# A change to a kernel

A Trainium2 kernel in raw Bass for eight cores. Each change is traced through the code before it is run; then its result is given, and at the end why.

## The inputs

From the reference program:

~~~python
kernel_name = 'mk_seq_preln_d1_jaxref_1024_f5beac'
def setup_inputs(seed: int = 0):
    np.random.seed(seed)
    _w = jnp.asarray
    def _L0_attn_setup():
        import jax, jax.numpy as jnp
        import numpy as np
        HEADS = 16
        key = jax.random.key(seed)
        k0, k1, k2, k3 = jax.random.split(key, 4)
        B, S, E, D = (4, 2048, 1024, 64)
        return {'x': jax.random.normal(k0, (B, S, E), dtype=jnp.float32), 'Wq': jax.random.normal(k1, (E, D), dtype=jnp.float32) * E ** (-0.5), 'Wk': jax.random.normal(k2, (E, D), dtype=jnp.float32) * E ** (-0.5), 'Wv': jax.random.normal(k3, (E, D), dtype=jnp.float32) * E ** (-0.5)}
    _L0_attn_in = _L0_attn_setup()
    def _L0_ffn_setup():
        import jax, jax.numpy as jnp
        import numpy as np
        DIM = 1024
        def _reference_tuple_inner(x, W_r, W_k, W_v, mu_r, mu_k):
            B, T, C = x.shape
            x_prev = jnp.concatenate([jnp.zeros((B, 1, C), x.dtype), x[:, :-1, :]], axis=1)
            xr = mu_r * x + (1.0 - mu_r) * x_prev
            xk = mu_k * x + (1.0 - mu_k) * x_prev
            r = jax.nn.sigmoid(jnp.einsum('btc,dc->btd', xr, W_r))
            k = jnp.einsum('btc,dc->btd', xk, W_k)
            k_act = jnp.square(jax.nn.relu(k))
            out = r * jnp.einsum('btc,dc->btd', k_act, W_v)
            new_state = x[:, -1, :]
            return (out, new_state)
        key = jax.random.key(seed)
        ks = jax.random.split(key, 6)
        B, T, C = (8, 2048, DIM)
        x = jax.random.normal(ks[0], (B, T, C), dtype=jnp.float32)
        s = 1.0 / np.sqrt(C)
        W_r = jax.random.uniform(ks[1], (C, C), jnp.float32, -s, s)
        W_k = jax.random.uniform(ks[2], (C, C), jnp.float32, -s, s)
        W_v = jax.random.uniform(ks[3], (C, C), jnp.float32, -s, s)
        mu_r = jax.random.uniform(ks[4], (C,), jnp.float32)
        mu_k = jax.random.uniform(ks[5], (C,), jnp.float32)
        return {'x': x, 'W_r': W_r, 'W_k': W_k, 'W_v': W_v, 'mu_r': mu_r, 'mu_k': mu_k}
    _L0_ffn_in = _L0_ffn_setup()
    _d = {
        "L0_attn_x": _L0_attn_in["x"],
        "L0_attn_Wq": _L0_attn_in["Wq"],
        "L0_attn_Wk": _L0_attn_in["Wk"],
        "L0_attn_Wv": _L0_attn_in["Wv"],
        "L0_ffn_W_r": _L0_ffn_in["W_r"],
        "L0_ffn_W_k": _L0_ffn_in["W_k"],
        "L0_ffn_W_v": _L0_ffn_in["W_v"],
        "L0_ffn_mu_r": _L0_ffn_in["mu_r"],
        "L0_ffn_mu_k": _L0_ffn_in["mu_k"],
    }
    _x0 = _d["L0_attn_x"]
    _d["L0_attn_x"] = jax.random.normal(jax.random.fold_in(jax.random.key(seed), 1), (4, 4096, 1024), dtype=_x0.dtype)
    del _x0
    return _d
~~~

## The kernel

This version passes the check below. Parts that the changes do not touch are left out, as marked.

~~~python
import numpy as np
from contextlib import ExitStack
import concourse.bass as bass
import concourse.mybir as mybir
from concourse.bass_utils import run_bass_kernel_spmd
F32 = mybir.dt.float32
BF16 = mybir.dt.bfloat16
AF = mybir.ActivationFunctionType
ALU = mybir.AluOpType
AX = mybir.AxisListType
S = 4096
C = 1024
D = 64
CT = 8
KT = 32
TT = 32
TOWN = 16
EPS = 1e-5
RC = 1.0 / C
NPT = 16
NA = 8
NF2 = 20
FBLK = [1, 2, 3, 0]
LN2SEQ = [3] + list(range(4, 16)) + [0, 1, 2]
_PROGRAM_CACHE = {}
def unit_order():
    groups = [[], [], [], [], [], [], [], []]
    for kt in range(4):
        for n in range(4):
            groups[n].append((kt, 512 * n, 512))
    for kt in range(4, 8):
        groups[1].append((kt, 0, 1024))
    for kt in range(8, 12):
        groups[2].append((kt, 0, 1024))
    for kt in range(4, 12):
        groups[3].append((kt, 1024, 1024))
    for kt in range(12, 16):
        for i0 in (0, 1024):
            groups[3].append((kt, i0, 1024))
    for kt in range(16, 20):
        for i0 in (0, 1024):
            groups[4].append((kt, i0, 1024))
    for kt in range(16):
        groups[5].append((kt, 2048, 1024))
    for kt in range(16):
        groups[7].append((kt, 3072, 1024))
    for kt in range(16, 20):
        for i0 in (2048, 3072):
            groups[7].append((kt, i0, 1024))
    for kt in range(20, 32):
# ... lines 51 to 53 left out
def build_program():
    nc = bass.Bass("TRN2", target_bir_lowering=False)
    x_in = nc.dram_tensor("x_in", [S, C], F32, kind="ExternalInput").ap()
    wqk_in = nc.dram_tensor("wqk_in", [128, 8 * 128], F32, kind="ExternalInput").ap()
    wv_in = nc.dram_tensor("wv_in", [128, 8 * D], F32, kind="ExternalInput").ap()
    wr_in = nc.dram_tensor("wr_in", [128, 8 * C], F32, kind="ExternalInput").ap()
    wk_in = nc.dram_tensor("wk_in", [128, 8 * C], F32, kind="ExternalInput").ap()
    wv2_in = nc.dram_tensor("wv2_in", [128, 8 * C], F32, kind="ExternalInput").ap()
    mu_in = nc.dram_tensor("mu_in", [128, 16], F32, kind="ExternalInput").ap()
    xh_in = nc.dram_tensor("xh_in", [128, 8], F32, kind="ExternalInput").ap()
    hmask_in = nc.dram_tensor("hmask_in", [128, 1], F32, kind="ExternalInput").ap()
    idsw_in = nc.dram_tensor("idsw_in", [128, 256], F32, kind="ExternalInput").ap()
    y_out = nc.dram_tensor("y_out", [2048, C], F32, kind="ExternalOutput").ap()
    groups = unit_order()
    units = [u for g in groups for u in g]
    NU = len(units)
# ... lines 70 to 93 left out
    with ctx:
        idsw = e(nc.sbuf_tensor("idsw", [128, 256], BF16))
        identf = e(nc.sbuf_tensor("identf", [128, 128], F32))
        mu = e(nc.sbuf_tensor("mu", [128, 16], F32))
        hmask = e(nc.sbuf_tensor("hmask", [128, 1], F32))
        xh = e(nc.sbuf_tensor("xh", [128, 8], F32))
        onesf = e(nc.sbuf_tensor("onesf", [128, 128], F32))
        mhalf = e(nc.sbuf_tensor("mhalf", [128, 2], F32))
        dumb = e(nc.sbuf_tensor("dumb", [128, 4], F32))
        bnst = e(nc.sbuf_tensor("bnst", [128, 4, 12], F32))
        ag = e(nc.sbuf_tensor("ag", [128, TT, 2], F32))
        nmean = e(nc.sbuf_tensor("nmean", [128, TT], F32))
        vpe = e(nc.sbuf_tensor("vpe", [128, TT], F32))
        rstd = e(nc.sbuf_tensor("rstd", [128, TT], F32))
        so = e(nc.sbuf_tensor("so", [128, TOWN], F32))
        sp = e(nc.sbuf_tensor("sp", [128, TOWN], F32))
        mo = e(nc.sbuf_tensor("mo", [128, TOWN], F32))
        mean2 = e(nc.sbuf_tensor("mean2", [128, TOWN], F32))
        nmean2 = e(nc.sbuf_tensor("nmean2", [128, TOWN], F32))
        sm2 = e(nc.sbuf_tensor("sm2", [128, TOWN], F32))
        var2 = e(nc.sbuf_tensor("var2", [128, TOWN], F32))
        vpe2 = e(nc.sbuf_tensor("vpe2", [128, TOWN], F32))
        rstd2 = e(nc.sbuf_tensor("rstd2", [128, TOWN], F32))
        nmr2 = e(nc.sbuf_tensor("nmr2", [128, TOWN], F32))
        negm = e(nc.sbuf_tensor("negm", [128, KT], F32))
        ellp = e(nc.sbuf_tensor("ellp", [128, KT * 8], F32))
        ell = e(nc.sbuf_tensor("ell", [128, KT], F32))
        rell = e(nc.sbuf_tensor("rell", [128, KT], F32))
        hx = e(nc.sbuf_tensor("hx", [128, 16], F32))
        hs = e(nc.sbuf_tensor("hs", [128, 8], F32))
        hz = e(nc.sbuf_tensor("hz", [128, 8], F32))
        junkL = e(nc.sbuf_tensor("junkL", [128, 3, 1024 + KT], BF16))
        vs = e(nc.sbuf_tensor("vs", [128, KT * D], BF16))
        def opens(cms):
            return [cm.__enter__() for cm in cms]
        def closes(cms):
            for cm in reversed(cms):
                cm.__exit__(None, None, None)
        wqk_cm = [nc.sbuf_tensor("wqk", [128, 8, 128], BF16),
                  nc.sbuf_tensor("wv", [128, 8, D], BF16)]
        wqk, wv = opens(wqk_cm)
        closes(wqk_cm)
        xf_cm = [nc.sbuf_tensor("xf", [128, TOWN, D], F32)]
        xf, = [e(cm) for cm in xf_cm]
        p0_cm = [nc.sbuf_tensor("P0", [128, 16, 2048], BF16)]
        P0, = opens(p0_cm)
        closes(p0_cm)
        x1_cm = [nc.sbuf_tensor("x1", [128, TOWN, C], F32)]
        x1, = [e(cm) for cm in x1_cm]
        r1a_cm = [nc.sbuf_tensor("xst", [128, 8, C], F32),
                  nc.sbuf_tensor("zst", [128, 8, C], BF16),
                  nc.sbuf_tensor("zT", [128, 2, 8, 1024], BF16)]
        xst, zst, zT = opens(r1a_cm)
        closes(r1a_cm)
        r1b_cm = [nc.sbuf_tensor("wr", [128, 8, C], BF16),
                  nc.sbuf_tensor("wk", [128, 8, C], BF16),
                  nc.sbuf_tensor("wv2", [128, 8, C], BF16),
                  nc.sbuf_tensor("z1T", [128, 8, 1040], BF16),
                  nc.sbuf_tensor("xr", [128, 8, 512], BF16),
                  nc.sbuf_tensor("z1", [128, 2, C], BF16),
                  nc.sbuf_tensor("z1k", [128, C], BF16),
                  nc.sbuf_tensor("fill1", [128, 448], F32)]
        wr, wk, wv2, z1T, xr, z1, z1k, _f1 = [e(cm) for cm in r1b_cm]
        r2a_cm = [nc.sbuf_tensor("qk1", [128, S], BF16),
                  nc.sbuf_tensor("qk2", [128, S], BF16),
                  nc.sbuf_tensor("Prot", [128, 4, 2048], BF16),
                  nc.sbuf_tensor("junk", [128, 3, 1024], BF16),
                  nc.sbuf_tensor("vT", [128, 2, 512], BF16),
                  nc.sbuf_tensor("v_sb", [128, 4, 2, 4, D], BF16)]
        qk1, qk2, Prot, junk, vT, v_sb = opens(r2a_cm)
        closes(r2a_cm)
        r2b_cm = [nc.sbuf_tensor("dxk", [128, 2, 8, 512], BF16),
                  nc.sbuf_tensor("rr", [128, 4, C], BF16),
                  nc.sbuf_tensor("ka", [128, 8, 512], BF16),
                  nc.sbuf_tensor("tmp", [128, C], F32),
                  nc.sbuf_tensor("out_tok", [128, TOWN, D], F32),
                  nc.sbuf_tensor("rl", [128, 2, 1024], BF16)]
        dxk, rr, ka, tmp, out_tok, rl = [e(cm) for cm in r2b_cm]
        outT = tmp
        w8 = tmp[:, 0:512].rearrange("p (a d) -> p a d", d=D)
        F = [e(nc.psum_tensor(f"F{i}", [128, 1024], F32)) for i in range(2)]
        tx_cm = [nc.psum_tensor(f"tx{i}", [128, 8, 128], BF16) for i in range(2)]
        tx = opens(tx_cm)
        closes(tx_cm)
        F.append(e(nc.psum_tensor("F2", [128, 1024], F32)))
        tb_cm = [nc.psum_tensor(f"tb{i}", [128, 8, 128], BF16) for i in range(2)]
        tb = opens(tb_cm)
        closes(tb_cm)
        tf_cm = [nc.psum_tensor(f"tf{i}", [128, 512], F32) for i in range(2)]
        tf = opens(tf_cm)
        closes(tf_cm)
        acc = e(nc.psum_tensor("acc", [128, 1024], F32))
        sem = lambda name: e(nc.semaphore(name))
        D_ID = sem("D_ID")
        D_WQK = sem("D_WQK")
        D_WV = sem("D_WV")
        D_C = sem("D_C")
        D_X = [sem(f"D_X{s}") for s in range(8)]
        D_ZT = [sem(f"D_ZT{s}") for s in range(8)]
        D_R = [sem(f"D_R{t}") for t in range(TOWN)]
        D_WR = sem("D_WR")
        D_WK = sem("D_WK")
        D_WV2 = sem("D_WV2")
        D_T2 = [sem(f"D_T2{i}") for i in range(2)]
        D_Y = sem("D_Y")
        V_C = sem("V_C")
        V_ST = sem("V_ST")
        G_ST = sem("G_ST")
        G_Z = sem("G_Z")
        P_T = sem("P_T")
        A_T = sem("A_T")
        V_T = sem("V_T")
        P_QK = sem("P_QK")
        V_QK = sem("V_QK")
        P_SW = sem("P_SW")
        V_SW = sem("V_SW")
        P_V = sem("P_V")
        V_V = sem("V_V")
        P_VT = sem("P_VT")
        V_VT = sem("V_VT")
        P_MX = sem("P_MX")
        V_MX = sem("V_MX")
        P_S = sem("P_S")
        A_EXP = sem("A_EXP")
        V_VS = sem("V_VS")
        P_O = sem("P_O")
        A_OT = sem("A_OT")
        V_OT = sem("V_OT")
        P_OTT = sem("P_OTT")
        A_TOK = sem("A_TOK")
        V_XF = sem("V_XF")
        V_X1 = sem("V_X1")
        V_ST2 = sem("V_ST2")
        R_ST2 = sem("R_ST2")
        V_NM = sem("V_NM")
        A_SD = sem("A_SD")
        A_Z1 = sem("A_Z1")
        P_T2 = sem("P_T2")
        A_T2 = sem("A_T2")
        G_C0 = sem("G_C0")
        V_D = sem("V_D")
        V_XR = sem("V_XR")
        V_XK = sem("V_XK")
        P_R = sem("P_R")
        A_SIG = sem("A_SIG")
        P_K = sem("P_K")
        A_RL = sem("A_RL")
        A_KA = sem("A_KA")
        P_F = sem("P_F")
        V_TMP = sem("V_TMP")
        V_Y = sem("V_Y")
        P_H = sem("P_H")
        V_H = sem("V_H")
        G_H = sem("G_H")
        block = e(nc.Block())
        def own_p(kt):
            return P0[:, kt, :] if kt < 16 else Prot[:, kt % 4, :]
        zt_n = lambda i: 16 * ((i - NPT) // 8 + 1)
        def vkt(kt):
            return v_sb[:, kt // 8, (kt // 4) % 2, kt % 4, :]
        c_blk = lambda q: 16 + 512 * (FBLK[q] % 2)
        xr_n = lambda q, j: min(j + 1, 3) if q == 0 else 2 * q + 2 + j // 2
        LN2GRP = [(3, 8), (8, 16), (0, 3)]
        ln2_grp = lambda t_: 0 if 3 <= t_ < 8 else 1 if t_ >= 8 else 2
        x1_n = lambda q, j: 2 + 4 * q + j
        NP2 = 5
        t2_n = lambda s: 16 * ((s - NP2) // 2 + 1)
        @block.sync
        def _(sy):
            def load_x(i):
                if i >= 8:
                    sy.wait_ge(G_Z, i - 7)
                sy.dma_start(out=xst[:, i % 8, :],
                             in_=x_in[i * 128:(i + 1) * 128, :]).then_inc(D_X[i % 8], 16)
            for i in range(8):
                load_x(i)
            sy.dma_start(out=identf[:, :], in_=idsw_in[:, 0:128]).then_inc(D_C, 16)
            sy.dma_start(out=mu[:, :], in_=mu_in).then_inc(D_C, 16)
            sy.dma_start(out=hmask[:, :], in_=hmask_in).then_inc(D_C, 16)
            sy.dma_start(out=xh[:, :], in_=xh_in).then_inc(D_C, 16)
            for i in range(TT):
                if i >= NPT:
                    sc = i // 8
                    sy.wait_ge(G_Z, i + 1)
                    if i % 8 == 0 and sc >= 2:
                        sy.wait_ge(P_QK, 2 * (sc - 2) + 2)
                        sy.wait_ge(P_V, 2 * (sc - 2) + 2)
                    sy.dma_start_transpose(
                        out=zT[:, sc % 2, :, (i % 8) * 128:(i % 8 + 1) * 128],
                        in_=zst[:, i % 8, :]).then_inc(D_ZT[i % 8], 16)
                if i + 8 < TT:
                    load_x(i + 8)
            for t_ in range(TOWN):
                sy.wait_ge(P_O, 4 * (t_ + 1))
                sy.dma_start(out=x1[:, t_, :],
                             in_=x_in[t_ * 128:(t_ + 1) * 128, :]).then_inc(D_R[t_], 16)
            for q in range(4):
                if q < 3:
                    for j in range(4):
                        s = x1_n(q + 1, j) - 1
                        t_ = LN2SEQ[s] if s < 16 else 3
                        c0 = 16 + 128 * (t_ % 8)
                        if s < 16:
                            sy.wait_ge(A_Z1, s + 1)
                        else:
                            sy.wait_ge(D_T2[s % 2], t2_n(s - 2))
                        sy.wait_ge(V_XK, q)
                        sy.dma_start_transpose(
                            out=z1T[:, :, c0:c0 + 128],
                            in_=z1[:, s % 2, :] if s < 16 else z1k[:, :]
                            ).then_inc(D_T2[s % 2], 16)
                for j in range(4):
                    t_ = 4 * FBLK[q] + j
                    for h in range(2 if 4 * q + j == 15 else 1):
                        cs = slice(512 * h, 512 * h + 512) if 4 * q + j == 15 else slice(0, C)
                        sy.wait_ge(V_Y, 4 * q + j + 1 + h)
                        sy.dma_start(out=y_out[t_ * 128:(t_ + 1) * 128, cs],
                                     in_=x1[:, t_, cs]).then_inc(D_Y, 16)
            sy.wait_ge(D_Y, 16 * (TOWN + 1))
        @block.gpsimd
        def _(g):
# ... lines 315 to 318 left out
            g.wait_ge(V_C, 2)
            def scale(a, w, n):
                g.wait_ge(V_ST, 3 * (a + w))
                g.tensor_scalar(nmean[:, a:a + w], ag[:, a:a + w, 0], -1.0, None,
                                ALU.mult).then_inc(G_ST, 1)
                g.tensor_scalar(vpe[:, a:a + w], ag[:, a:a + w, 1], EPS, None,
                                ALU.add).then_inc(G_ST, 1)
                g.wait_ge(G_ST, 3 * n + 2)
                g.tensor_tensor(rstd[:, a:a + w], vpe[:, a:a + w],
                                bass.AP(mhalf, 0, [[2, 128], [0, w]]),
                                ALU.pow).then_inc(G_ST, 1)
                g.wait_ge(G_ST, 3 * n + 3)
            def apply(i):
                if NPT <= i - 8:
                    g.wait_ge(D_ZT[i % 8], zt_n(i - 8))
                elif i >= 8:
                    g.wait_ge(P_T, i - 7)
                g.tensor_scalar(zst[:, i % 8, :], xst[:, i % 8, :],
                                nmean[:, i:i + 1], rstd[:, i:i + 1],
                                ALU.add, ALU.mult).then_inc(G_Z, 1)
            for h in range(8):
                scale(2 * h, 2, h)
                apply(2 * h)
                apply(2 * h + 1)
                if h == 1:
                    g.dma_start(out=wv[:, :, :].rearrange("p a b -> p (a b)"),
                                in_=wv_in).then_inc(D_WV, 16)
            for n in range(4, 8):
                scale(4 * n, 4, n + 4)
                for i in range(4 * n, 4 * n + 4):
                    apply(i)
            g.wait_ge(G_Z, TT)
            for i in range(TT - 8, TT):
                g.wait_ge(D_ZT[i % 8], zt_n(i))
            g.dma_start(out=wr[:, :, :].rearrange("p a b -> p (a b)"),
                        in_=wr_in).then_inc(D_WR, 16)
            g.dma_start(out=wk[:, :, :].rearrange("p a b -> p (a b)"),
                        in_=wk_in).then_inc(D_WK, 16)
            g.dma_start(out=wv2[:, :, :].rearrange("p a b -> p (a b)"),
                        in_=wv2_in).then_inc(D_WV2, 16)
            for i in (1, 2):
                a, b = LN2GRP[i]
                g.wait_ge(V_ST2, 11 * i + 11)
                g.wait_ge(R_ST2, i)
                g.tensor_tensor(rstd2[:, a:b], vpe2[:, a:b],
                                bass.AP(mhalf, 0, [[2, 128], [0, b - a]]),
                                ALU.pow).then_inc(R_ST2, 1)
            g.wait_ge(A_T2, 5)
            g.wait_ge(V_XK, 1)
            g.tensor_copy(z1T[:, :, 15:16], z1T[:, :, 1039:1040]).then_inc(G_C0, 1)
            g.wait_ge(V_H, 7)
            g.tensor_tensor(hs[:, 4:5], hs[:, 3:4], mhalf[:, 0:1], ALU.pow).then_inc(G_H, 1)
        @block.vector
        def _(v):
            v.memset(mhalf[:, :], -0.5).then_inc(V_C, 1)
            v.memset(onesf[:, :], 1.0).then_inc(V_C, 1)
            v.memset(dumb[:, :], 0.0).then_inc(V_C, 1)
            def stats_a(i):
                v.wait_ge(D_X[i % 8], 16 * (i // 8 + 1))
                v.bn_stats(bnst[:, i % 4, 0:6], xst[:, i % 8, 0:512]).then_inc(V_ST, 1)
            def stats_b(i):
                v.bn_stats(bnst[:, i % 4, 6:12], xst[:, i % 8, 512:1024]).then_inc(V_ST, 1)
                v.wait_ge(V_ST, 3 * i + 2)
                v.bn_aggr(ag[:, i, :], bnst[:, i % 4, :]).then_inc(V_ST, 1)
            def stats(i):
                stats_a(i)
                stats_b(i)
            def t_evac(i):
                v.wait_ge(P_T, i + 1)
                v.tensor_copy(zT[:, i // 8, :, (i % 8) * 128:(i % 8 + 1) * 128],
                              tx[i % 2][:, :, :]).then_inc(V_T, 1)
            def qk_evac(n):
                v.wait_ge(P_QK, n + 1)
                v.tensor_copy(qk1[:, n * 512:(n + 1) * 512], tf[0][:, :]).then_inc(V_QK, 1)
            def sw_evac(n):
                v.wait_ge(P_SW, n + 1)
                v.tensor_copy(qk2[:, n * 512:(n + 1) * 512], tf[1][:, :]).then_inc(V_SW, 1)
            def v_evac(sc):
                v.wait_ge(P_V, 2 * sc + 2)
                v.tensor_copy(vT[:, sc % 2, :], tf[1][:, :]).then_inc(V_V, 1)
            def vt_evac(sc):
                v.wait_ge(P_VT, sc + 1)
                v.tensor_copy(v_sb[:, sc, :, :, :],
                              tb[1][:, 0:4, :].rearrange("p m (h d) -> p h m d", d=D)
                              ).then_inc(V_VT, 1)
            def mx(n):
                v.wait_ge(P_MX, n + 1)
                v.reduce_max(negm[:, 4 * n:4 * n + 4],
                             tf[0][:, :].rearrange("p (a b) -> p a b", b=128),
                             axis=AX.X, negate=True).then_inc(V_MX, 1)
            for i in range(9):
                stats(i)
            qk_evac(0)
            stats_a(9)
            sw_evac(0)
            stats_b(9)
            mx(0)
            stats(10)
            stats(11)
            stats(12)
            t_evac(8)
            stats(13)
            qk_evac(1)
            t_evac(9)
            t_evac(10)
            sw_evac(1)
            mx(1)
            t_evac(11)
            stats(14)
            v_evac(0)
            stats(15)
            qk_evac(2)
            stats_a(16)
            vt_evac(0)
            mx(2)
            sw_evac(2)
            stats_b(16)
            t_evac(12)
            stats_a(17)
            t_evac(13)
            stats_b(17)
            t_evac(14)
            t_evac(15)
            stats(18)
            qk_evac(3)
            stats_a(19)
            sw_evac(3)
            mx(3)
            stats_b(19)
            stats(20)
            stats(21)
            v_evac(1)
            stats(22)
            vt_evac(1)
            stats(23)
            qk_evac(4)
            stats_a(24)
            sw_evac(4)
            mx(4)
            stats_b(24)
            stats(25)
            qk_evac(5)
            stats_a(26)
            sw_evac(5)
            mx(5)
            stats_b(26)
            stats(27)
            v_evac(2)
            stats(28)
            vt_evac(2)
            stats(29)
            stats(30)
            stats(31)
            qk_evac(6)
            sw_evac(6)
            mx(6)
            qk_evac(7)
            sw_evac(7)
            mx(7)
            v_evac(3)
            vt_evac(3)
            def x_fold(t_):
                v.wait_ge(D_R[t_], 16)
                v.reduce_sum(xf[:, t_, :], x1[:, t_, :].rearrange("p (j d) -> p d j", d=D),
                             axis=AX.X).then_inc(V_XF, 1)
            for kt in range(KT):
                v.wait_ge(A_EXP, last_unit[kt] + 1)
                v.reduce_sum(ell[:, kt:kt + 1], ellp[:, 8 * kt:8 * kt + pieces[kt]],
                             axis=AX.X).then_inc(V_VS, 1)
                v.wait_ge(V_VS, 3 * kt + 1)
                v.reciprocal(rell[:, kt:kt + 1], ell[:, kt:kt + 1]).then_inc(V_VS, 1)
                v.wait_ge(V_VS, 3 * kt + 2)
                v.tensor_scalar(vs[:, kt * D:(kt + 1) * D], vkt(kt),
                                rell[:, kt:kt + 1], None, ALU.mult).then_inc(V_VS, 1)
                if 16 <= kt < 31:
                    x_fold(kt - 16)
                if kt == 29:
                    x_fold(15)
            v.wait_ge(P_O, 4 * KT)
            v.tensor_copy(outT[:, 512:1024], acc[:, 512:1024]).then_inc(V_OT, 1)
            def ln2_x1(s):
                t_ = LN2SEQ[s]
                v.tensor_tensor(
                    x1[:, t_, :], x1[:, t_, :],
                    bass.AP(out_tok, t_ * D, [[TOWN * D, 128], [0, 16], [1, D]]),
                    ALU.add).then_inc(V_X1, 1)
            def ln2_stats(i):
                a, b = LN2GRP[i]
                n = 11 * i
                o = out_tok[:, a:b, :]
                w = w8[:, 0:b - a, :]
                v.reduce_sum(so[:, a:b], o, axis=AX.X).then_inc(V_ST2, 1)
                if i:
                    v.wait_ge(V_ST2, n)
                v.scalar_tensor_tensor(w, o, 8.0, xf[:, a:b, :],
                                       ALU.mult, ALU.add).then_inc(V_ST2, 1)
                v.wait_ge(V_ST2, n + 1)
                v.tensor_scalar(mo[:, a:b], so[:, a:b], 1.0 / D, None,
                                ALU.mult).then_inc(V_ST2, 1)
                v.wait_ge(V_ST2, n + 2)
                v.tensor_tensor(w, w, o, ALU.mult).then_inc(V_ST2, 1)
                v.wait_ge(V_ST2, n + 3)
                v.tensor_tensor(mean2[:, a:b], mo[:, a:b], ag[:, a:b, 0],
                                ALU.add).then_inc(V_ST2, 1)
                v.wait_ge(V_ST2, n + 4)
                v.reduce_sum(sp[:, a:b], w, axis=AX.X).then_inc(V_ST2, 1)
                v.wait_ge(V_ST2, n + 5)
                v.tensor_tensor(sm2[:, a:b], mean2[:, a:b], ag[:, a:b, 0],
                                ALU.add).then_inc(V_ST2, 1)
                v.wait_ge(V_ST2, n + 6)
                v.scalar_tensor_tensor(var2[:, a:b], sp[:, a:b], 2.0 * RC, ag[:, a:b, 1],
                                       ALU.mult, ALU.add).then_inc(V_ST2, 1)
                v.wait_ge(V_ST2, n + 7)
                v.tensor_tensor(sm2[:, a:b], sm2[:, a:b], mo[:, a:b],
                                ALU.mult).then_inc(V_ST2, 1)
                v.tensor_scalar(nmean2[:, a:b], mean2[:, a:b], -1.0, None,
                                ALU.mult).then_inc(V_ST2, 1)
                v.wait_ge(V_ST2, n + 9)
                v.scalar_tensor_tensor(vpe2[:, a:b], var2[:, a:b], EPS, sm2[:, a:b],
                                       ALU.add, ALU.subtract).then_inc(V_ST2, 1)
            def ln2_shift(i):
                a, b = LN2GRP[i]
                if i == 0:
                    v.wait_ge(A_SD, 1)
                    v.reciprocal(rstd2[:, a:b], vpe2[:, a:b]).then_inc(R_ST2, 1)
                v.wait_ge(R_ST2, i + 1)
                v.tensor_tensor(nmr2[:, a:b], nmean2[:, a:b], rstd2[:, a:b],
                                ALU.mult).then_inc(V_NM, 1)
            def mix_d(c0, w, o, q, n_d):
                v.tensor_tensor(dxk[:, q % 2, :, o:o + w], z1T[:, :, c0:c0 + w],
                                z1T[:, :, c0 - 1:c0 + w - 1], ALU.subtract).then_inc(V_D, 1)
                v.wait_ge(V_D, n_d)
            def mix_r(c0, w, o, q):
                for ct in range(CT):
                    ins = v.scalar_tensor_tensor(
                        xr[:, ct, o:o + w], dxk[:, q % 2, ct, o:o + w], mu[:, ct:ct + 1],
                        z1T[:, ct, c0 - 1:c0 + w - 1], ALU.mult, ALU.add)
                ins.then_inc(V_XR, 1)
            def mix_k(q):
                c0 = c_blk(q)
                v.wait_ge(V_XR, xr_n(q, 3))
                for ct in range(CT):
                    ins = v.scalar_tensor_tensor(
                        dxk[:, q % 2, ct, :], dxk[:, q % 2, ct, :], mu[:, 8 + ct:9 + ct],
                        z1T[:, ct, c0 - 1:c0 + 511], ALU.mult, ALU.add)
                ins.then_inc(V_XK, 1)
            v.wait_ge(A_TOK, 1)
            ln2_x1(0)
            v.wait_ge(A_TOK, 2)
            v.wait_ge(V_XF, TOWN)
            ln2_stats(0)
            ln2_shift(0)
            for s in range(1, 5):
                ln2_x1(s)
            v.wait_ge(D_C, 64)
            v.wait_ge(A_T2, 2)
            mix_d(c_blk(0), 128, 0, 0, 1)
            mix_r(c_blk(0), 128, 0, 0)
            v.wait_ge(A_T2, 3)
            mix_d(c_blk(0) + 128, 128, 128, 0, 2)
            mix_r(c_blk(0) + 128, 128, 128, 0)
            v.wait_ge(A_T2, 5)
            mix_d(c_blk(0) + 256, 256, 256, 0, 3)
            mix_r(c_blk(0) + 256, 256, 256, 0)
            for q in range(4):
                mix_k(q)
                if q == 1:
                    v.wait_ge(P_H, 3)
                    v.wait_ge(V_H, 3)
                    v.reduce_sum(hs[:, 0:2],
                                 tf[1][:, 0:16].rearrange("p (a b) -> p a b", b=8),
                                 axis=AX.X).then_inc(V_H, 1)
                    v.wait_ge(V_H, 4)
                    v.tensor_scalar(hs[:, 5:7], hs[:, 0:2], RC, None,
# ... lines 593 to 597 left out
                    v.scalar_tensor_tensor(hs[:, 3:4], hs[:, 6:7], EPS, hs[:, 2:3],
                                           ALU.add, ALU.subtract).then_inc(V_H, 1)
                if q == 0:
                    ln2_stats(1)
# ... lines 602 to 633 left out
                for j in range(4):
# ... lines 635 to 639 left out
                    if 4 * q + j < 15:
# ... lines 641 to 643 left out
                        v.tensor_tensor(x1[:, t_, :], x1[:, t_, :], tmp[:, :],
                                        ALU.add).then_inc(V_Y, 1)
                    else:
                        for h in range(2):
# ... lines 648 to 652 left out
                            v.tensor_tensor(x1[:, t_, cs], x1[:, t_, cs], tmp[:, cs],
                                            ALU.add).then_inc(V_Y, 1)
                    if q == 0 and j == 0:
                        v.wait_ge(P_H, 2)
                        v.tensor_copy(hs[:, 7:8], tf[0][:, 0:1]).then_inc(V_H, 1)
                        v.wait_ge(V_H, 1)
                        v.tensor_scalar(hx[:, 0:8], xh[:, :], hs[:, 7:8], None,
                                        ALU.add).then_inc(V_H, 1)
                        v.wait_ge(V_H, 2)
                        v.tensor_tensor(hx[:, 8:16], hx[:, 0:8], hx[:, 0:8],
                                        ALU.mult).then_inc(V_H, 1)
        @block.tensor
        def _(t):
            ident = idsw[:, 0:128]
            swap = idsw[:, 128:256]
            def T(i):
                t.wait_ge(G_Z, i + 1)
                if i - 2 >= NA:
                    t.wait_ge(V_T, i - 1 - NA)
                elif i >= 2:
                    t.wait_ge(A_T, i - 1)
                for ct in range(CT):
                    ins = t.transpose(tx[i % 2][:, ct, :],
                                      zst[:, i % 8, ct * 128:(ct + 1) * 128], ident)
                ins.then_inc(P_T, 1)
            def QK(n):
                if n == 0:
                    t.wait_ge(D_WQK, 16)
                if n < 2:
                    t.wait_ge(A_T, 4 * n + 4)
                elif n < 4:
                    t.wait_ge(V_T, 4 * n + 4 - NA)
                else:
                    for i in range(4 * n, 4 * n + 4):
                        t.wait_ge(D_ZT[i % 8], zt_n(i))
                if n >= 1:
                    t.wait_ge(V_MX, n)
                for ct in range(CT):
                    ins = t.matmul(tf[0][:, :], wqk[:, ct, :],
                                   zT[:, (n // 2) % 2, ct, (n % 2) * 512:(n % 2 + 1) * 512],
                                   start=(ct == 0), stop=(ct == CT - 1),
                                   skip_group_check=True)
                ins.then_inc(P_QK, 1)
            def SW(n):
                t.wait_ge(V_QK, n + 1)
                if n % 2:
                    t.wait_ge(V_SW, n)
                elif n:
                    t.wait_ge(V_VT, n // 2)
                t.matmul(tf[1][:, :], swap, qk1[:, n * 512:(n + 1) * 512],
                         start=True, stop=True, skip_group_check=True).then_inc(P_SW, 1)
            def MX(n):
                h = slice(64, 128) if n else slice(0, 64)
                kk, qq = (qk1, qk2) if n else (qk2, qk1)
                t.wait_ge(V_QK, n + 1)
                if n == 0:
                    t.wait_ge(V_SW, 1)
                for a in range(4):
                    kt = 4 * n + a
                    ins = t.matmul(tf[0][:, a * 128:(a + 1) * 128],
                                   kk[h, kt * 128:(kt + 1) * 128], qq[h, 0:512:4],
                                   start=True, stop=True, skip_group_check=True,
                                   tile_position=(64 if n else 0, 0))
                ins.then_inc(P_MX, 1)
            def VP(sc):
                if sc == 0:
                    t.wait_ge(D_WV, 16)
                t.wait_ge(V_SW, 2 * sc + 2)
                for ct in range(CT):
                    for h in range(2):
                        ins = t.matmul(tf[1][64 * h:64 * h + 64, :], wv[:, ct, :],
                                       zT[:, sc % 2, ct, h * 512:(h + 1) * 512],
                                       start=(ct == 0), stop=(ct == CT - 1),
                                       skip_group_check=True, tile_position=(0, 64 * h))
                        if ct == CT - 1:
                            ins.then_inc(P_V, 1)
            def VT(sc):
                t.wait_ge(V_V, sc + 1)
                for m in range(4):
                    ins = t.transpose(tb[1][:, m, :],
                                      vT[:, sc % 2, m * 128:(m + 1) * 128], ident)
                ins.then_inc(P_VT, 1)
            def fill(u_):
                kt, i0, w = units[u_]
                if u_ in g_first:
                    t.wait_ge(V_SW, g_first[u_] + 1)
                if u_ == NF2:
                    t.wait_ge(V_T, NPT - NA)
                if f_prev[u_] >= 0:
                    t.wait_ge(A_EXP, f_prev[u_] + 1)
                f = F[f_of[u_]]
                t.matmul(f[:, 0:512], qk2[0:64, kt * 128:(kt + 1) * 128],
                         qk1[0:64, i0:i0 + 512], start=True, stop=True,
# ... lines 746 to 750 left out
            def out_mm(kt):
                t.wait_ge(V_VS, 3 * kt + 3)
                for w in (0, 2, 1, 3):
                    half = w // 2
                    t.matmul(acc[64 * half:64 * half + 64, (w % 2) * 512:(w % 2 + 1) * 512],
                             vs[:, kt * D:(kt + 1) * D],
                             own_p(kt)[:, w * 512:(w + 1) * 512],
                             start=(kt == 0), stop=(kt == KT - 1), skip_group_check=True,
                             tile_position=(0, 64 * half)).then_inc(P_O, 1)
            begun = 0
            def scores(n):
                nonlocal begun
                for _ in range(n):
                    fill(begun)
                    begun += 1
            t.wait_ge(D_ID, 16)
            T(0)
            T(1)
            T(2)
            T(3)
            QK(0)
            T(4)
            T(5)
            SW(0)
            T(6)
            MX(0)
            scores(1)
            T(7)
            scores(2)
            T(8)
            QK(1)
            scores(1)
            T(9)
            T(10)
            SW(1)
            MX(1)
            T(11)
            scores(1)
            VP(0)
            QK(2)
            scores(1)
            VT(0)
            scores(1)
            MX(2)
            SW(2)
            scores(2)
            T(12)
            scores(1)
            T(13)
            scores(1)
            T(14)
            scores(1)
            T(15)
            scores(2)
            QK(3)
            scores(2)
            SW(3)
            MX(3)
            scores(2)
            VP(1)
            scores(3)
            VT(1)
            scores(8)
            QK(4)
            scores(3)
            SW(4)
            MX(4)
            scores(4)
            QK(5)
            scores(3)
            SW(5)
            MX(5)
            scores(1)
            VP(2)
            scores(3)
            VT(2)
            scores(8)
            QK(6)
            scores(3)
            SW(6)
            MX(6)
            scores(3)
            QK(7)
            scores(3)
            SW(7)
            MX(7)
            scores(1)
            VP(3)
            scores(2)
            VT(3)
            nxt = begun
            done = 0
            t.wait_ge(V_MX, 8)
            t.wait_ge(V_VT, 4)
            while nxt < NU:
                fill(nxt)
                if done < KT and last_unit[done] + 4 <= nxt:
                    out_mm(done)
                    done += 1
                nxt += 1
            for kt in range(done, KT):
                out_mm(kt)
            t.wait_ge(A_EXP, NU)
            t.wait_ge(D_C, 64)
            for j in range(8):
# ... lines 856 to 863 left out
            def T2(s):
                if s >= 2:
                    t.wait_ge(A_T2, s - 1)
                t.wait_ge(A_Z1, s + 1)
                for ct in range(CT):
                    src = (z1k[:, ct * 128:(ct + 1) * 128] if s == 0
                           else z1[:, s % 2, ct * 128:(ct + 1) * 128])
                    ins = t.transpose(tb[s % 2][:, ct, :], src, ident)
                ins.then_inc(P_T2, 1)
# ... lines 873 to 964 left out
        def _(sc):
            sc.wait_ge(V_C, 3)
            sc.activation(dumb[:, 1:2], dumb[:, 0:1], AF.Exp)
            def t_evac(i):
                sc.wait_ge(P_T, i + 1)
                sc.activation(zT[:, i // 8, :, (i % 8) * 128:(i % 8 + 1) * 128],
                              tx[i % 2][:, :, :], AF.Copy).then_inc(A_T, 1)
            def exps(u_):
                kt, i0, w = units[u_]
                if u_ in g_first:
                    sc.wait_ge(V_MX, g_first[u_] + 1)
                if i0 == 0 and kt >= 20:
                    sc.wait_ge(P_O, 4 * (kt - 3))
                if i0 < 2048:
                    dst = own_p(kt)[:, i0:i0 + w]
                elif i0 == 2048:
                    dst = junk[:, u_ % 3, :]
                else:
                    dst = junkL[:, u_ % 3, 31 - kt:31 - kt + 1024]
                sc.wait_ge(P_S, ps_after[u_])
                sc.activation(dst, F[f_of[u_]][:, 0:w], AF.Exp, bias=negm[:, kt:kt + 1],
                              accum_out=ellp[:, ell_col[u_]:ell_col[u_] + 1]
                              ).then_inc(A_EXP, 1)
            for i in range(NA - 1):
                t_evac(i)
            exps(0)
            t_evac(NA - 1)
            for u_ in range(1, NU):
                exps(u_)
            sc.wait_ge(P_O, 4 * KT)
            sc.activation(outT[:, 0:512], acc[:, 0:512], AF.Copy).then_inc(A_OT, 1)
            sc.activation(dumb[:, 2:3], dumb[:, 0:1], AF.Sqrt)
            for h in range(2):
                sc.wait_ge(P_OTT, h + 1)
                sc.activation(
                    out_tok[:, :, :].rearrange("p (h j) d -> p h j d",
                                               h=2)[:, :, 4 * h:4 * h + 4, :],
                    F[0][:, 512 * h:512 * h + 512].rearrange("p (j h d) -> p h j d", h=2, d=D),
                    AF.Copy).then_inc(A_TOK, 1)
            def ln2_apply(s):
                t_ = LN2SEQ[s]
                sc.wait_ge(V_X1, s + 1)
                sc.wait_ge(V_NM, ln2_grp(t_) + 1)
                if 3 <= s < NP2 + 2:
                    sc.wait_ge(P_T2, s - 1)
                elif s >= NP2 + 2:
                    sc.wait_ge(D_T2[s % 2], t2_n(s - 2))
                sc.activation(z1k[:, :] if s == 0 else z1[:, s % 2, :], x1[:, t_, :],
                              AF.Identity,
                              bias=nmr2[:, t_:t_ + 1],
                              scale=rstd2[:, t_:t_ + 1]).then_inc(A_Z1, 1)
            def t2_evac(s):
                c0 = 16 + 128 * (LN2SEQ[s] % 8)
                sc.wait_ge(P_T2, s + 1)
                if s == 0:
                    sc.activation(z1T[:, :, 527:528], tb[0][:, :, 127:128],
                                  AF.Copy).then_inc(A_T2, 1)
                else:
                    sc.activation(z1T[:, :, c0:c0 + 128], tb[s % 2][:, :, :],
                                  AF.Copy).then_inc(A_T2, 1)
            def sig(q, j):
                sc.wait_ge(P_R, 4 * q + j + 1)
                if q >= 1:
                    sc.wait_ge(V_TMP, 4 * (q - 1) + j + 1)
                f = F[j % 3] if j < 3 else F[1]
                sc.activation(rr[:, j, :], f[:, :], AF.Sigmoid).then_inc(A_SIG, 1)
            def relu_sq(q, k_):
                sc.wait_ge(P_K, 4 * q + k_ + 1)
                sc.activation(rl[:, k_ % 2, :], F[k_ % 3][:, :], AF.Relu).then_inc(A_RL, 1)
                if q >= 1 and k_ == 0:
                    sc.wait_ge(P_F, 4 * q)
                sc.wait_ge(A_RL, 4 * q + k_ + 1)
                sc.activation(ka[:, 2 * k_:2 * k_ + 2, :].rearrange("p a b -> p (a b)"),
                              rl[:, k_ % 2, :], AF.Square).then_inc(A_KA, 1)
# ... lines 1039 to 1084 left out
    def rows(w):
        n = w.shape[1]
        return np.ascontiguousarray(w.reshape(8, 128, n).transpose(1, 0, 2).reshape(128, 8 * n))
    wqk = rows(np.concatenate([Wq, Wk], axis=1))
    wv = rows(Wv)
    wr, wk, wv2 = rows(Wr.T), rows(Wkf.T), rows(Wvf.T)
# ... lines 1091 to 1119 left out
~~~

## The check

Each version is built for the chip and then run in the instruction-level simulator with its race detector on. The run must end, and the outputs must be finite and agree with the reference within bounds. A version can fail by a data race, a semaphore race, a deadlock, NaN or inf, wrong values, a read of memory that it has not written, or a refusal by the build. The simulator fills memory that was never written with NaN and refuses most reads of bytes that still belong to an earlier tile.

## Change 1, to the kernel above

~~~diff
--- before.py
+++ after.py
@@ -148,12 +148,16 @@
         r1b_cm = [nc.sbuf_tensor("wr", [128, 8, C], BF16),
                   nc.sbuf_tensor("wk", [128, 8, C], BF16),
                   nc.sbuf_tensor("wv2", [128, 8, C], BF16),
-                  nc.sbuf_tensor("z1T", [128, 8, 1040], BF16),
-                  nc.sbuf_tensor("xr", [128, 8, 512], BF16),
+                  nc.sbuf_tensor("z1T", [128, 8, 1040], BF16)]
+        wr, wk, wv2, z1T = [e(cm) for cm in r1b_cm]
+        fold_cm = [nc.sbuf_tensor("fold", [128, 896], F32)]
+        fold, = opens(fold_cm)
+        closes(fold_cm)
+        r1c_cm = [nc.sbuf_tensor("xr", [128, 8, 512], BF16),
                   nc.sbuf_tensor("z1", [128, 2, C], BF16),
                   nc.sbuf_tensor("z1k", [128, C], BF16),
                   nc.sbuf_tensor("fill1", [128, 448], F32)]
-        wr, wk, wv2, z1T, xr, z1, z1k, _f1 = [e(cm) for cm in r1b_cm]
+        xr, z1, z1k, _f1 = [e(cm) for cm in r1c_cm]
         r2a_cm = [nc.sbuf_tensor("qk1", [128, S], BF16),
                   nc.sbuf_tensor("qk2", [128, S], BF16),
                   nc.sbuf_tensor("Prot", [128, 4, 2048], BF16),
@@ -221,7 +225,7 @@
         V_OT = sem("V_OT")
         P_OTT = sem("P_OTT")
         A_TOK = sem("A_TOK")
-        V_XF = sem("V_XF")
+        G_XF = sem("G_XF")
         V_X1 = sem("V_X1")
         V_ST2 = sem("V_ST2")
         R_ST2 = sem("R_ST2")
@@ -265,24 +269,31 @@
                     sy.wait_ge(G_Z, i - 7)
                 sy.dma_start(out=xst[:, i % 8, :],
                              in_=x_in[i * 128:(i + 1) * 128, :]).then_inc(D_X[i % 8], 16)
-            for i in range(8):
+            def turn_z(i):
+                sc = i // 8
+                sy.wait_ge(G_Z, i + 1)
+                if i % 8 == 0:
+                    sy.wait_ge(P_QK, 2 * (sc - 2) + 2)
+                    sy.wait_ge(P_V, 2 * (sc - 2) + 2)
+                sy.dma_start_transpose(
+                    out=zT[:, sc % 2, :, (i % 8) * 128:(i % 8 + 1) * 128],
+                    in_=zst[:, i % 8, :]).then_inc(D_ZT[i % 8], 16)
+            for i in range(24):
+                load_x(i)
+            turn_z(16)
+            turn_z(17)
+            load_x(24)
+            load_x(25)
+            for i in range(18, 24):
+                turn_z(i)
+            for i in range(26, TT):
                 load_x(i)
             sy.dma_start(out=identf[:, :], in_=idsw_in[:, 0:128]).then_inc(D_C, 16)
             sy.dma_start(out=mu[:, :], in_=mu_in).then_inc(D_C, 16)
             sy.dma_start(out=hmask[:, :], in_=hmask_in).then_inc(D_C, 16)
             sy.dma_start(out=xh[:, :], in_=xh_in).then_inc(D_C, 16)
-            for i in range(TT):
-                if i >= NPT:
-                    sc = i // 8
-                    sy.wait_ge(G_Z, i + 1)
-                    if i % 8 == 0 and sc >= 2:
-                        sy.wait_ge(P_QK, 2 * (sc - 2) + 2)
-                        sy.wait_ge(P_V, 2 * (sc - 2) + 2)
-                    sy.dma_start_transpose(
-                        out=zT[:, sc % 2, :, (i % 8) * 128:(i % 8 + 1) * 128],
-                        in_=zst[:, i % 8, :]).then_inc(D_ZT[i % 8], 16)
-                if i + 8 < TT:
-                    load_x(i + 8)
+            for i in range(24, TT):
+                turn_z(i)
             for t_ in range(TOWN):
                 sy.wait_ge(P_O, 4 * (t_ + 1))
                 sy.dma_start(out=x1[:, t_, :],
@@ -336,17 +347,13 @@
                 g.tensor_scalar(zst[:, i % 8, :], xst[:, i % 8, :],
                                 nmean[:, i:i + 1], rstd[:, i:i + 1],
                                 ALU.add, ALU.mult).then_inc(G_Z, 1)
-            for h in range(8):
+            for h in range(TT // 2):
                 scale(2 * h, 2, h)
                 apply(2 * h)
                 apply(2 * h + 1)
                 if h == 1:
                     g.dma_start(out=wv[:, :, :].rearrange("p a b -> p (a b)"),
                                 in_=wv_in).then_inc(D_WV, 16)
-            for n in range(4, 8):
-                scale(4 * n, 4, n + 4)
-                for i in range(4 * n, 4 * n + 4):
-                    apply(i)
             g.wait_ge(G_Z, TT)
             for i in range(TT - 8, TT):
                 g.wait_ge(D_ZT[i % 8], zt_n(i))
@@ -356,6 +363,20 @@
                         in_=wk_in).then_inc(D_WK, 16)
             g.dma_start(out=wv2[:, :, :].rearrange("p a b -> p (a b)"),
                         in_=wv2_in).then_inc(D_WV2, 16)
+            for t_ in range(TOWN):
+                g.wait_ge(D_R[t_], 16)
+                n = 4 * t_
+                g.tensor_tensor(fold[:, 0:512], x1[:, t_, 0:512], x1[:, t_, 512:1024],
+                                ALU.add).then_inc(G_XF, 1)
+                g.wait_ge(G_XF, n + 1)
+                g.tensor_tensor(fold[:, 512:768], fold[:, 0:256], fold[:, 256:512],
+                                ALU.add).then_inc(G_XF, 1)
+                g.wait_ge(G_XF, n + 2)
+                g.tensor_tensor(fold[:, 768:896], fold[:, 512:640], fold[:, 640:768],
+                                ALU.add).then_inc(G_XF, 1)
+                g.wait_ge(G_XF, n + 3)
+                g.tensor_tensor(xf[:, t_, :], fold[:, 768:832], fold[:, 832:896],
+                                ALU.add).then_inc(G_XF, 1)
             for i in (1, 2):
                 a, b = LN2GRP[i]
                 g.wait_ge(V_ST2, 11 * i + 11)
@@ -451,12 +472,11 @@
             stats(22)
             vt_evac(1)
             stats(23)
+            stats(24)
+            stats(25)
             qk_evac(4)
-            stats_a(24)
             sw_evac(4)
             mx(4)
-            stats_b(24)
-            stats(25)
             qk_evac(5)
             stats_a(26)
             sw_evac(5)
@@ -477,10 +497,6 @@
             mx(7)
             v_evac(3)
             vt_evac(3)
-            def x_fold(t_):
-                v.wait_ge(D_R[t_], 16)
-                v.reduce_sum(xf[:, t_, :], x1[:, t_, :].rearrange("p (j d) -> p d j", d=D),
-                             axis=AX.X).then_inc(V_XF, 1)
             for kt in range(KT):
                 v.wait_ge(A_EXP, last_unit[kt] + 1)
                 v.reduce_sum(ell[:, kt:kt + 1], ellp[:, 8 * kt:8 * kt + pieces[kt]],
@@ -490,14 +506,11 @@
                 v.wait_ge(V_VS, 3 * kt + 2)
                 v.tensor_scalar(vs[:, kt * D:(kt + 1) * D], vkt(kt),
                                 rell[:, kt:kt + 1], None, ALU.mult).then_inc(V_VS, 1)
-                if 16 <= kt < 31:
-                    x_fold(kt - 16)
-                if kt == 29:
-                    x_fold(15)
             v.wait_ge(P_O, 4 * KT)
             v.tensor_copy(outT[:, 512:1024], acc[:, 512:1024]).then_inc(V_OT, 1)
             def ln2_x1(s):
                 t_ = LN2SEQ[s]
+                v.wait_ge(D_R[t_], 16)
                 v.tensor_tensor(
                     x1[:, t_, :], x1[:, t_, :],
                     bass.AP(out_tok, t_ * D, [[TOWN * D, 128], [0, 16], [1, D]]),
@@ -565,7 +578,7 @@
             v.wait_ge(A_TOK, 1)
             ln2_x1(0)
             v.wait_ge(A_TOK, 2)
-            v.wait_ge(V_XF, TOWN)
+            v.wait_ge(G_XF, 4 * TOWN)
             ln2_stats(0)
             ln2_shift(0)
             for s in range(1, 5):
@@ -777,9 +790,9 @@
             scores(1)
             T(7)
             scores(2)
-            T(8)
             QK(1)
             scores(1)
+            T(8)
             T(9)
             T(10)
             SW(1)
@@ -815,7 +828,7 @@
             scores(3)
             SW(4)
             MX(4)
-            scores(4)
+            scores(6)
             QK(5)
             scores(3)
             SW(5)
@@ -824,7 +837,7 @@
             VP(2)
             scores(3)
             VT(2)
-            scores(8)
+            scores(7)
             QK(6)
             scores(3)
             SW(6)
@@ -985,11 +998,9 @@
                 sc.activation(dst, F[f_of[u_]][:, 0:w], AF.Exp, bias=negm[:, kt:kt + 1],
                               accum_out=ellp[:, ell_col[u_]:ell_col[u_] + 1]
                               ).then_inc(A_EXP, 1)
-            for i in range(NA - 1):
+            for i in range(NA):
                 t_evac(i)
-            exps(0)
-            t_evac(NA - 1)
-            for u_ in range(1, NU):
+            for u_ in range(NU):
                 exps(u_)
             sc.wait_ge(P_O, 4 * KT)
             sc.activation(outT[:, 0:512], acc[:, 0:512], AF.Copy).then_inc(A_OT, 1)
~~~

### Trace

1. The diff, hunk by hunk.
- Allocation: `fold` [128, 896] F32 is opened and closed after `z1T`, so it shares addresses with `xr` and what follows.
- Semaphore `V_XF` becomes `G_XF`.
- Sync: 24 loads first, then `turn_z(16)`, `turn_z(17)`, loads 24 and 25, `turn_z` 18 to 23, loads 26 to 31, the D_C constants, `turn_z` 24 to 31.
- GpSimd: `scale` always in pairs (h 0 to 15); a four-step fold of `x1[:, t_, :]` into `xf`.
- Vector: `stats(24)` and `stats(25)` before `qk_evac(4)`; `x_fold` removed; `ln2_x1` waits on D_R; `G_XF` is awaited at 64.
- Tensor: T(8) after QK(1); scores 4 to 6 and 8 to 7.
- ACT: all eight `t_evac` precede `exps(0)`.

2. Space and aliasing of `fold`. Its offset in this region is 3*16384 + 16640 = 65792, and it ends at 69376. The region's total stays 81920, because `fold` is closed before `xr` opens there. In the older layout `zT` starts at 32768 + 16384 = 49152, so slot 1 starts at 65536 and `fold` lies in slot 1. Could QK(6), QK(7) or VP(3) still be reading it? Each fold waits `D_R[t_]`, whose DMA waits `P_O >= 4*(t_+1)`. `out_mm(0)` follows VP(3) on TensorE, and the Trainium skill's TensorE page says matmuls start and complete in program order. The `turn_z` writes are covered by GpSimd's own `D_ZT` waits for 24 to 31. That closes the older side. On the newer side, `mix_r` writes `xr` on Vector after `v.wait_ge(G_XF, 4 * TOWN)`, hence after every fold.

3. The inside of the fold. For t_=0, counts 1, 2 and 3 guard the three dependent steps; for t_=7, n=28 and the waits are 29, 30, 31; for t_=15, 61, 62, 63, and the total reaches 64. Does the next trip overwrite `fold[:, 0:512]` while step 2 reads it? Step 3 waited n+2 first, so step 2 is complete. Step 3's input is finished by the n+3 wait, and step 4's read of 768:896 is included in the next trip's n+6 count. All operands are F32 in SBUF, legal for GpSimd. `xf` is 4096 bytes at the old `wqk`/`wv` addresses, whose last reader VP(3) precedes P_O.

4. Sync order: can 24 loads ahead of the first `turn_z` stall? `load_x(23)` waits G_Z 16, and `apply(15)` needs P_T 8 and stats through 15. `turn_z(16)` waits G_Z 17, P_QK 2, P_V 2. `apply(16)` needs P_T 9, stats 16 and 17 (V_ST 54), and both loads are issued earlier. VP(0) needs V_SW 2 only. `load_x(24)` and `load_x(25)` need G_Z 17 and 18. `turn_z` 18 to 23 need stats through 23, which Vector runs before `qk_evac(4)`, and P_T up to 16.

5. Vector's `stats(24)`, `stats(25)` need those two loads, which need only `turn_z(17)` ahead of them. QK(4) then needs D_ZT for 16 to 19, i.e. V_ST 60. `turn_z(23)` needs V_ST 72. Loads 26 to 31 follow, with G_Z 19 to 24. `turn_z(24)` needs G_Z 25, P_QK 4, P_V 4; `apply(24)` waits `D_ZT[0]` at zt_n(16)=16 and V_ST 78. No cycle. The zT slot-0 reuse keeps its P_QK and P_V waits at i=16, slot 1 at i=24.

6. Pairs of `scale`: G_ST waits are 3h+2 and 3h+3, ending at 47 and 48; each trip makes three increments. Consistent.

7. Tensor and ACT order. Vector's `t_evac(8)` precedes `qk_evac(1)`, while T(8) now follows QK(1) and one fill. QK(1) needs A_T 8 and V_MX 1; `mx(0)` precedes `t_evac(8)`. ACT's `t_evac(7)` before `exps(0)` needs T(7), which follows only fill 0. fill, the tables f_prev and ps_after, and part of unit_order are partly left out, so their exact reuse distance is not visible; only fill 0 lies between, and it has no predecessor unit.

8. Fill counts. Printed groups 0 to 5 have sizes 4, 8, 8, 20, 8 and 16 (if the left-out lines add only to later groups). Running totals: 32 before MX(4), then 38, 41, 42, 45, 52, 55, 58, 61, 62, 64. Unit 40, first of group 4, now follows QK(5) and needs V_SW 5, supplied by `sw_evac(4)`, which precedes `qk_evac(5)`. Unit 48 needs V_SW 6 after VT(2); `sw_evac(5)` precedes `v_evac(2)`. Units through 63 are filled before the tail loop, so `nxt` starts at 64. No new wait is circular.

9. The removed `x_fold` carried two relations. On the D_R side, `v.wait_ge(D_R[t_], 16)` moved into `ln2_x1`, so x1's load is ordered before Vector's update. The other is that x_fold's read of `x1[:, t_, :]` preceded the in-place update, both being on Vector with Vector's own `V_VS` waits between them. The read is now on GpSimd: `g.tensor_tensor(fold[:, 0:512], x1[:, t_, 0:512], x1[:, t_, 512:1024], ...)`.

10. Is each GpSimd read ordered before the matching Vector write? Vector runs:
`v.wait_ge(A_TOK, 1)`, `ln2_x1(0)`, `v.wait_ge(A_TOK, 2)`, `v.wait_ge(G_XF, 4 * TOWN)`.
`LN2SEQ[0]` is 3, so `ln2_x1(0)` writes `x1[:, 3, :]` before the G_XF wait. The GpSimd read is step 1 of t_=3, whose completion raises G_XF to 13. Vector's waits before that write are A_TOK 1 and `D_R[3]` 16. `D_R[3]` is the common release of both accesses; it orders neither against the other.

11. Could A_TOK carry the order indirectly? A_TOK comes from ACT after P_OTT, which comes from TensorE after the scores and A_OT/V_OT-style work; P_O 128 comes from TensorE. None of these depends on GpSimd past its weight DMAs. The new name `G_XF` is awaited only by GpSimd itself and by the late Vector wait; the left-out lines are untouched by the diff and cannot name it. GpSimd's next signal, `R_ST2`, comes after all folds and is awaited later still. So the read of x1 slot 3 and its overwrite have no ordering. The Trainium skill's architecture page says engines run in parallel and order only through semaphores. The remaining slots, s=1 to 15, are updated after `G_XF >= 64` and are safe.

12. Weighing. The schedule very likely runs the t_=3 fold well before A_TOK, so values would probably be right and no hang shows. But the check includes a race detector, and slot 3 has an unordered read (GpSimd) and write (Vector) on every schedule. No deadlock, space or unwritten-read fault appeared earlier. The forecast is a data race on `x1[:, 3, :]` between the fold's first add and `ln2_x1(0)`.

Verdict before the run: it fails with a data race (chance of passing: 7 in 100).

### Result

The version failed with a data race.

~~~text
RaceCondition: Single-core race (core 0)
WRITE(x1) without proper synchronization with prior op READ(x1) which is Pool instruction #103, but this WRITE is only synchronized with Pool instructions through #87.
Prior Instruction I-441 :  PL TensorTensor out=[dt.float32@fold_set:[[896, 128], [1, 512]]] in=[dt.float32@x1_set+3072:[[16384, 128], [1, 512]], dt.float32@x1_set+3584:[[16384, 128], [1, 512]]] op=AluOpType.add  update:S[G_XF]++1
Current Instruction I-996 : DVE TensorTensor out=[dt.float32@x1_set+3072:[[16384, 128], [1, 1024]]] in=[dt.float32@x1_set+3072:[[16384, 128], [1, 1024]], dt.float32@out_tok_set+192:[[1024, 128], [0, 16], [1, 64]]] op=AluOpType.add  update:S[V_X1]++1
~~~

## Trying a fix

Steps 9 to 11 found this. `x1_set+3072` is slot 3 (3*1024): I-441 is the fold's first add for `t_` 3, and I-996 is `ln2_x1(0)`. The write must wait for `G_XF` 13; a wait inside `ln2_x1` keeps the planned order.

~~~diff
--- before.py
+++ after.py
@@ -512,4 +512,5 @@
                 t_ = LN2SEQ[s]
                 v.wait_ge(D_R[t_], 16)
+                v.wait_ge(G_XF, 4 * t_ + 1)
                 v.tensor_tensor(
                     x1[:, t_, :], x1[:, t_, :],
~~~

Slot 3's update now waits for count 13, raised by the add that reads the slot. Later slots already follow the wait for 64. Increment 14 comes after GpSimd's own wait for 13, so the new wait meets no uncounted racing increment. The folds need only `D_R` and earlier work, so no cycle forms. The remaining risk is a later fault that the early stop hid, though `fold`, `xf` and `xr` are ordered by the wait for 64. Chance of passing: 90 in 100.

The patched version passed the check.

The run confirms the cause and the patch; the patched version was not run on a chip. The patch cures the fault: count 13 is the increment of the add that reads slot 3, so nothing beyond that read and the Pool work before it is awaited. The fifteen later updates already follow the wait for 64, and their copies of the line add no order. It gives up only the freedom to update slot 3 before that add.

## Why change 1 failed

The deciding rule is on the Trainium skill's architecture page: engines run in parallel, and only semaphores order them. Before the change `x_fold` and `ln2_x1` both ran on Vector, and Vector's own `V_VS` waits after each fold covered it, so the read came before the in-place write. On a chip a late fold would sum an already updated x1 and spoil `xf`. Whether GpSimd could fall so far behind is not run.

The trace in hindsight. The forecast of the trace was right, and step 10 decided it.

Step 1 is false where it says that `fold` shares addresses with `xr` "and what follows": `fold` takes 3,584 bytes and `xr` takes 8,192 from the same offset, so in the newer layout `fold` lies within `xr` alone. Step 2, which orders `fold` against `xr`, stands.

Step 4 is false where it says "VP(0) needs V_SW 2 only". For sc == 0 the code also has `t.wait_ge(D_WV, 16)`; GpSimd issues that DMA at h == 1, so the absence of a cycle stands.

Steps 7 and 8 rested partly on left-out lines of `fill` and `unit_order`. The pass of the patched version, with only one wait line added, settles in the simulator the doubts of steps 2 to 8 about the aliasing of `fold` and the new orders. The claim in step 12 that values would probably be right is a guess, not run.

To carry over. When a read moves to another engine, list every later write of those bytes, and check that each is ordered after the read, by a wait on the new reader's semaphore or through a chain of other waits. A wait that stands only before the consumer of the result does not cover a write that comes earlier.
